# A change to a kernel

A Trainium2 kernel in raw Bass. Each change is traced through the code before it is run; then its result is given, and at the end why.

## The inputs

From the reference program:

~~~python
kernel_name = 'mk_adj_ffn_d1_adj_r2_26b363'
_drawn_inputs = setup_inputs
def setup_inputs(seed: int=0):
    np.random.seed(seed)
    _w = jnp.asarray
    def _rec_inputs():
        import jax
        import jax.numpy as jnp
        _gk = jax.random.key(seed)
        x = -0.0005207 + 1.001 * jax.random.normal(jax.random.fold_in(_gk, 1), (32, 256, 256), jnp.float32)
        _a = jax.random.bernoulli(jax.random.fold_in(_gk, 2), 0.015625, (32, 256, 256))
        adj = _a.astype(jnp.int32)
        return (x, adj)
    x, adj = _rec_inputs()
    def _L0_gnn_setup():
        import jax, jax.numpy as jnp
        import numpy as np
        NEG_INF = -1e+30
        NEG_SLOPE = 0.2
        key = jax.random.key(seed)
        k1, k2, k3, k4, k5 = jax.random.split(key, 5)
        B, N, D, H = (2, 1024, 256, 8)
        k = D // H
        return {'x': jax.random.normal(k1, (B, N, D), dtype=jnp.float32), 'A': jax.random.randint(k2, (B, N, N), 0, 2, dtype=jnp.int32), 'W_proj': jax.random.normal(k3, (D, D), dtype=jnp.float32) * (1.0 / np.sqrt(D)), 'W_att': jax.random.normal(k4, (H, 2 * k), dtype=jnp.float32) * (1.0 / np.sqrt(2 * k)), 'b_att': jax.random.normal(k5, (H,), dtype=jnp.float32) * 0.01}
    _L0_gnn_all = _L0_gnn_setup()
    _L0_gnn_in = {k: v for k, v in _L0_gnn_all.items() if k in ('W_proj', 'W_att', 'b_att')}
    del _L0_gnn_all
    def _L0_ffn_setup():
        import jax, jax.numpy as jnp
        import numpy as np
        B, C, IN_LEN, OUT_LEN, E, TOP_K, N_I = (1, 4096, 256, 256, 8, 2, 16)
        key = jax.random.key(seed)
        ks = jax.random.split(key, 8)
        w = lambda k, shape, sc=0.02: jax.random.normal(k, shape, dtype=jnp.float32) * sc
        return {'x': jax.random.normal(ks[0], (B, C, IN_LEN), dtype=jnp.float32), 'Ins_tk': jax.random.normal(ks[1], (B, N_I, OUT_LEN), dtype=jnp.float32), 'gate_w': w(ks[2], (IN_LEN, E)), 'expert_w': w(ks[3], (E, IN_LEN, OUT_LEN)), 'expert_b': jnp.zeros((E, OUT_LEN), dtype=jnp.float32), 'gamma_w': w(ks[4], (E, OUT_LEN)), 'beta_w': w(ks[5], (E, OUT_LEN, OUT_LEN)), 'rmod_w': w(ks[6], (OUT_LEN, E))}
    _L0_ffn_all = _L0_ffn_setup()
    _L0_ffn_in = {k: v for k, v in _L0_ffn_all.items() if k in ('Ins_tk', 'gate_w', 'expert_w', 'expert_b', 'gamma_w', 'beta_w', 'rmod_w')}
    del _L0_ffn_all
    return {'x': x, 'adj': adj, 'L0_gnn_W_proj': _L0_gnn_in['W_proj'], 'L0_gnn_W_att': _L0_gnn_in['W_att'], 'L0_gnn_b_att': _L0_gnn_in['b_att'], 'L0_ffn_Ins_tk': _L0_ffn_in['Ins_tk'], 'L0_ffn_gate_w': _L0_ffn_in['gate_w'], 'L0_ffn_expert_w': _L0_ffn_in['expert_w'], 'L0_ffn_expert_b': _L0_ffn_in['expert_b'], 'L0_ffn_gamma_w': _L0_ffn_in['gamma_w'], 'L0_ffn_beta_w': _L0_ffn_in['beta_w'], 'L0_ffn_rmod_w': _L0_ffn_in['rmod_w']}
def setup_inputs(seed=0):
    import zlib
    import numpy as np
    out = dict(_drawn_inputs(seed))
    spreads = {'L0_ffn_expert_b': (0.0, 0.8)}
    factors = {'L0_gnn_b_att': 22.269,
     'L0_ffn_Ins_tk': 2.781,
     'L0_ffn_gate_w': 3.451,
     'L0_ffn_expert_w': 8.0,
     'L0_ffn_gamma_w': 8.0,
     'L0_ffn_beta_w': 2.882,
     'L0_ffn_rmod_w': 6.505}
    for name, (base, spread) in spreads.items():
        noise = np.random.default_rng([zlib.crc32(name.encode()), seed]).standard_normal(out[name].shape)
        drawn = base * np.exp(spread * noise) if base else spread * noise
        out[name] = jnp.asarray(drawn.astype(out[name].dtype))
    for name, factor in factors.items():
        out[name] = (out[name] * factor).astype(out[name].dtype)
    return out
~~~

## The kernel

This version passes the check below. Parts that the changes do not touch are left out, as marked.

~~~python
from contextlib import ExitStack
import concourse.bass as bass
from concourse import mybir
F32 = mybir.dt.float32
F32R = mybir.dt.float32r
BF16 = mybir.dt.bfloat16
I32 = mybir.dt.int32
ALU = mybir.AluOpType
ACT = mybir.ActivationFunctionType
AX = mybir.AxisListType
P = 128
EPS = 1e-5
SLOPE = 0.2
MASKED = -1e30
SENTINEL = -3e38
BOUND = 30.0
AR = 2
RING = 8
PARTS = 3
LAG = 5
FILL = 4
def program(nc, x, adj, W_proj, W_att, b_att, ins_tk, gate_w, expert_w, expert_b, gamma_t, beta_w, rmod_w, out):
    G, N, D = x.shape
    H, two_k = W_att.shape
    KH = two_k // 2
    E = gate_w.shape[1]
    NI = ins_tk.shape[1]
    T = N // P
    K = D // P
    HA = 2 * H
    X1 = KH + 1
    assert T == 2 and K == 2 and H * KH == D and D == N and E == 8 and G % 2 == 0
    row_dram = nc.dram_tensor("row_dram", [2, H * N], F32, kind="Internal").ap()
    with ExitStack() as ctx:
        def sb(name, shape, dt=F32):
            return ctx.enter_context(nc.sbuf_tensor(name, shape, dt))
        def bank(name, n=1):
            return ctx.enter_context(nc.psum_tensor(name, [P, 512] if n == 1 else [P, n, 512], F32))
        def sem(name):
            return ctx.enter_context(nc.semaphore(name))
# ... lines 41 to 60 left out
        Q = big[:, :, :, :].rearrange("p k e d -> p (k e d)").bitcast(BF16).rearrange("p (b u h i) -> p b u h i", b=2, u=T, h=H)
# ... lines 62 to 83 left out
        V = Vr[0:E, :]
# ... lines 85 to 89 left out
        xn = sb("xn", [P, T, D])
# ... lines 91 to 107 left out
        arow = sb("arow", [H, N])
# ... lines 109 to 148 left out
        bT, bX, bS = bank("bT"), bank("bX"), bank("bS")
# ... lines 150 to 153 left out
        names = """id_zero id_one eye16 consts w_in att_in small_in exp_in beta_in watt_prod watt_sum wp_hi wp_lo
            insm_mm insm_sb mod_mm mod_sb diag gate_hi gate_lo exp_scaled exp_hi exp_lo bet_mm v_raw v_hi v_lo v_sel v_sb
            wsq_d wsq_mm bnd_max bnd_ok flag_d x_in adj_in"""
        fast_names = """a_stats a_mv a_var a_rstd a_xn a_xT a_hi a_lo a_xp a_ev a_src a_beta a_mb a_mT a_mneg a_rT a_row
            row_out abc_in b_q b_thr b_t b_rho b_xe b_p0 b_r b_p1 b_p2 b_sum b_S b_Sb
            r_mm r_t0 r_n r_e r_ds r_rd r_o r_z r_x1
            c_stats c_mv c_var c_rstd c_xn c_xT c_hi c_lo c_lT c_lTs c_lb c_lg c_m8 c_vals c_lgm c_rep c_sel c_ex c_sum
            c_rec c_es c_cmb c_ch c_cl c_c3 c_cT c_cTs
            d_mm d_dve d_act d_link d_pool f_fin f_out"""
        slow_names = """stats_d mv_d vare_d rstd_d xn_d xT_mm xTh_d xTl_d xp_mm xh_d asrc_d adst_d mask1 mask2
# ... lines 164 to 169 left out
        def held(eng, name, value, const=("id_one", 2)):
            if isinstance(value, int):
                eng.wait_ge(s[name], value)
            else:
                register = eng.to_reg(value)
                eng.wait_ge(s[const[0]], const[1])
                eng.wait_ge(s[name], register)
        def fast_path(eng):
            eng.wait_ge(s["flag_d"], 1)
            return eng.value_load(flag[0:1, 0:1], min_val=0, max_val=1)
        def iterations(eng, body, end=G):
            def graphs(it):
                return [it - i if 0 <= it - i < G else None for i in range(LAG + 1)]
            for it in range(LAG + 1):
                body(it % 2, *graphs(it))
            with eng.Fori(LAG + 1, end, 2) as it:
                body(0, *(it - i for i in range(LAG + 1)))
                body(1, *(it + 1 - i for i in range(LAG + 1)))
            for it in range(end, G + LAG):
                body(it % 2, *graphs(it))
        def following(a):
            return None if a is None or (isinstance(a, int) and a + 1 == G) else a + 1
        block = ctx.enter_context(nc.Block())
        @block.sync
        def _(sp):
            def load_x(g, slot):
                sp.dma_start(x_all[:, slot], x[g].rearrange("(p t) d -> p t d", t=T)).then_inc(s["x_in"], 16)
            def load_adj(g, slot):
                sp.dma_start(adj_ring[:, slot], adj[g].rearrange("(p t) n -> p t n", t=T)).then_inc(s["adj_in"], 16)
            sp.dma_start(Wp[:, :, 0:D], W_proj.rearrange("(k p) o -> p k o", p=P)).then_inc(s["w_in"], 16)
            sp.dma_start(Watt[:, :, :, :].rearrange("p h c k -> p (h c k)"),
                         W_att.rearrange("h k -> (h k)").partition_broadcast(P)).then_inc(s["att_in"], 16)
            sp.dma_start(batt[:, :], b_att.partition_broadcast(P)).then_inc(s["att_in"], 16)
            load_x(0, 0)
            load_adj(0, 0)
            load_x(1, 1)
            sp.dma_start(insr[:, :], ins_tk[0]).then_inc(s["small_in"], 16)
            sp.dma_start(gate[:, :, :], gate_w.rearrange("(k p) e -> p k e", p=P)).then_inc(s["small_in"], 16)
            sp.dma_start(rmod[:, :, :], rmod_w.rearrange("(k p) e -> p k e", p=P)).then_inc(s["small_in"], 16)
            sp.dma_start(gammaT[:, :, :], gamma_t.rearrange("(k p) e -> p k e", p=P)).then_inc(s["small_in"], 16)
            sp.dma_start(expb[:, :], expert_b).then_inc(s["small_in"], 16)
            for k in range(K):
                sp.dma_start(big[:, k], expert_w[:, k * P:(k + 1) * P].rearrange("e p d -> p e d")).then_inc(s["exp_in"], 16)
            for k in range(K):
                sp.dma_start(beta_sb[:, k], beta_w[:, k * P:(k + 1) * P].rearrange("e p d -> p e d")).then_inc(s["beta_in"], 16)
            def body(par, a, b, r, c, d, f):
                if a is not None and not (isinstance(a, int) and a + 2 >= G):
                    sp.wait_ge(s["x_in"], (a + 2) * 16)
                    load_x(a + 2, (a + 2) % RING)
                if a is not None and not (isinstance(a, int) and a + 1 == G):
                    sp.wait_ge(s["adj_in"], (a + 1) * 16)
                    if not isinstance(a, int) or a >= 1:
                        sp.wait_ge(s["a_mb"], a)
                    load_adj(a + 1, 1 - par)
                if a is not None:
                    sp.wait_ge(s["a_row"], a + 1)
                    sp.dma_start(row_dram[par].rearrange("(h i) -> h i", h=H), arow[:, :]).then_inc(s["row_out"], 16)
                    sp.wait_ge(s["row_out"], (a + 1) * 16)
                    sp.dma_start(abc[:, par], row_dram[par].partition_broadcast(P)).then_inc(s["abc_in"], 16)
                if f is not None:
                    sp.wait_ge(s["f_fin"], f + 1)
                    sp.dma_start(out[f].rearrange("(p t) d -> p t d", t=T), acc2[:, 1 - par]).then_inc(s["f_out"], 16)
            with sp.If(fast_path(sp) == 1):
                iterations(sp, body, G - 4)
                sp.wait_ge(s["f_out"], G * 16)
            with sp.Else():
                sp.sem_inc(s["out_d"], 16)
                sp.wait_ge(s["bet_mm"], 1)
                for first, last in ((1, AR), (AR, G)):
                    with sp.Fori(first, last) as g:
                        if first == AR:
                            sp.wait_ge(s["x_in"], g * 16)
                            load_x(g, g)
                        sp.wait_ge(s["w_in"], 16)
                        sp.wait_ge(s["adj_in"], g * 16)
                        if first == AR:
                            sp.wait_ge(s["mask1"], (g - AR + 1) * T)
                        load_adj(g, g % AR)
                with sp.Fori(0, G) as g:
                    sp.wait_ge(s["e_acc"], (g + 1) * T * E)
                    sp.dma_start(out[g].rearrange("(p t) d -> p t d", t=T), acc[:, :, :]).then_inc(s["out_d"], 16)
                sp.wait_ge(s["out_d"], (G + 1) * 16)
        @block.gpsimd
        def _(pool):
# ... lines 254 to 274 left out
            def rsqrt(pre, g, m, v, o):
                held(pool, pre + "_mv", (g + 1) * T)
                pool.tensor_scalar(v[:, :], m[:, :, 1], EPS, 1.0, ALU.add, ALU.mult).then_inc(s[pre + "_var"], 1)
                pool.wait_ge(s[pre + "_var"], g + 1)
                pool.tensor_tensor(o[:, :], v[:, :], mhalf[:, :], ALU.pow).then_inc(s[pre + "_rstd"], 1)
            def expert_scaled():
                pool.wait_ge(s["exp_in"], 16 * K)
                pool.wait_ge(s["mod_sb"], 3)
                for half in range(2):
                    es = slice(half * E // 2, (half + 1) * E // 2)
                    pool.tensor_tensor(big[:, :, es, :], big[:, :, es, :],
                                       gam_all[:, es].unsqueeze(1).unsqueeze(3).broadcast_to([P, K, E // 2, D]), ALU.mult).then_inc(s["exp_scaled"], 1)
            def fold(t, g, q):
                y = ybuf[:, 2 * t:2 * t + 2]
                pool.wait_ge(s["d_act"], g * 4 + 3 + t)
                pool.tensor_tensor(y[:, 0], y[:, 0], y[:, 1], ALU.add).then_inc(s["d_pool"], 1)
                pool.wait_ge(s["d_pool"], g * 4 + 2 * t + 1)
                pool.tensor_tensor(yfold[:, q, t, :], y[:, 0, 0, :], y[:, 0, 1, :], ALU.add).then_inc(s["d_pool"], 1)
            def body(par, a, b, r, c, d, f):
                other = 1 - par
                xe_t = xe[:, :, :, :, :].rearrange("p t h c k -> p t (h c k)")
                def weighed():
                    pool.wait_ge(s["a_ev"], (b + 1) * T)
                    pool.wait_ge(s["a_beta"], b + 1)
                    if not (isinstance(b, int) and b == 0):
                        pool.wait_ge(s["b_p2"], b)
                    pool.tensor_tensor(xe[:, :, :, :, :].rearrange("p t h c k -> p (t h) c k"),
                                       xh1[:, other].rearrange("p t h k -> p (t h) k").unsqueeze(2).broadcast_to([P, T * H, 2, X1]),
                                       beta2[:, :, :, :].rearrange("p t h c -> p (t h) c").unsqueeze(3).broadcast_to([P, T * H, 2, X1]),
                                       ALU.mult).then_inc(s["b_xe"], 1)
                def quotient(t):
                    pool.wait_ge(s["r_rd"], r * T + t + 1)
                    pool.tensor_tensor(oo[:, t, :].rearrange("p (h k) -> p h k", h=H), nn[:, t, :, 0:KH],
                                       rden[:, t, :].unsqueeze(2).broadcast_to([P, H, KH]), ALU.mult).then_inc(s["r_o"], 1)
                if b is not None:
                    weighed()
                if c is not None:
                    rsqrt("c", c, mv2, vare2, rstd2)
                if f is not None:
                    fold(1, f, other)
                if r is not None:
                    quotient(0)
                if b is not None:
                    pool.wait_ge(s["b_p0"], b + 1)
                    pool.tensor_tensor(xe_t, xe_t, xp[:, other, :, 0, :], ALU.subtract).then_inc(s["b_r"], 1)
                    if not (isinstance(b, int) and b == 0):
                        pool.wait_ge(s["b_S"], b)
                    pool.tensor_tensor(xsum[:, :, :], xh1[:, other, 0, :, 0:KH], xh1[:, other, 1, :, 0:KH], ALU.add).then_inc(s["b_sum"], 1)
                if b is not None:
                    pool.wait_ge(s["b_p1"], b + 1)
                    pool.tensor_tensor(xp[:, other, :, 2, :], xe_t, xp[:, other, :, 1, :], ALU.subtract).then_inc(s["b_p2"], 1)
                if r is not None:
                    quotient(1)
                if d is not None:
                    fold(0, d, par)
                if following(a) is not None:
                    if a is not None:
                        pool.wait_ge(s["a_xn"], (a + 1) * T)
                    rsqrt("a", following(a), mv, vare, rstd)
            with pool.If(fast_path(pool) == 1):
# ... lines 335 to 354 left out
        def _(act):
            act.preload_act_table(ACT.Exp)
            def expert_upper():
                for half in range(2):
                    es = slice(half * E // 2, (half + 1) * E // 2)
                    act.wait_ge(s["exp_scaled"], half + 1)
                    for k in range(K):
                        ins = act.activation(Weh[:, k, es, :].rearrange("p e d -> p (e d)"),
                                             big[:, k, es, :].rearrange("p e d -> p (e d)"), ACT.Copy)
                    ins.then_inc(s["exp_hi"], 1)
            def body(par, a, b, r, c, d, f):
                other = 1 - par
                def scaled(k, y):
                    if d is None:
                        return
                    q, t = (k - 1) // T, (k - 1) % T
                    act.wait_ge(s["d_mm"], d * 9 + k + 1)
                    act.wait_ge(s["c_cmb"], d + 1)
                    if not (isinstance(d, int) and d == 0):
                        act.wait_ge(s["d_pool"], (d - 1) * 4 + 2 * (t + 1))
                    for i in range(2):
                        ins = act.activation(ybuf[:, y, i, :], bE[k % 3][:, i * D:(i + 1) * D], ACT.Copy,
                                             scale=cmb2[:, par, t, 2 * q + i:2 * q + i + 1])
                    ins.then_inc(s["d_act"], 1)
                def evacuate(t):
                    act.wait_ge(s["a_xp"], a * T + t + 1)
                    act.activation(xh1[:, par, t, :, 0:KH], bX[:, 0:D].rearrange("p (h k) -> p h k", h=H), ACT.Copy)
                    act.activation(ab[:, par, t, :], bX[:, D:D + HA], ACT.Copy).then_inc(s["a_ev"], 1)
                def part(i, ready):
                    act.wait_ge(s[ready], b + 1)
                    act.activation(xp[:, other, :, i, :], xe[:, :, :, :, :].rearrange("p t h c k -> p t (h c k)"),
                                   ACT.Copy).then_inc(s[f"b_p{i}"], 1)
                def crossings(pair):
                    if b is None:
                        return
                    if pair == 0:
                        act.wait_ge(s["abc_in"], (b + 1) * 16)
                    if not (isinstance(b, int) and b == 0):
                        act.wait_ge(s["b_q"], (b - 1) * 4 + pair + 1)
                    for h in (2 * pair, 2 * pair + 1):
                        for u in range(T):
                            ins = act.activation(tb[:, u, h, :], abc[:, other, h * N:(h + 1) * N], ACT.Identity,
                                                 bias=ab[:, other, u, H + h:H + h + 1])
                    ins.then_inc(s["b_t"], 1)
                if b is not None:
                    if not (isinstance(b, int) and b < 2):
                        act.wait_ge(s["r_t0"], (b - 1) * T)
                    act.wait_ge(s["a_src"], b + 1)
# ... lines 403 to 405 left out
                if a is not None:
                    act.wait_ge(s["a_xT"], a + 1)
                    act.activation(xTh[:, :, :, :].rearrange("p k t n -> p (k t n)"), bT[:, :], ACT.Copy).then_inc(s["a_hi"], 1)
                if b is not None:
                    part(0, "b_xe")
                scaled(1, 0)
                scaled(2, 2)
                if a is not None:
                    evacuate(0)
                if c is not None:
                    act.wait_ge(s["c_xT"], c + 1)
                    act.activation(fTh[:, other].rearrange("p k t n -> p (k t n)"), bT[:, :], ACT.Copy).then_inc(s["c_hi"], 1)
                crossings(1)
                if a is not None:
                    evacuate(1)
                if b is not None:
                    part(1, "b_r")
                if c is not None:
                    act.wait_ge(s["c_lT"], c + 1)
                    act.activation(lgT[:, :], bS[0:E, 0:N], ACT.Copy).then_inc(s["c_lTs"], 1)
                if a is not None:
                    act.wait_ge(s["a_ev"], (a + 1) * T)
                    act.activation(beta2[:, :, :, 0], ab[:, par, :, H:HA], ACT.Exp)
                    act.activation(beta2[:, :, :, 1], ab[:, par, :, H:HA], ACT.Exp, scale=SLOPE).then_inc(s["a_beta"], 1)
                crossings(2)
                if c is not None:
                    act.wait_ge(s["c_lgm"], c + 1)
                    act.activation(ex[:, :, :].rearrange("p t e -> p (t e)"), lgm[:, :, :].rearrange("p t e -> p (t e)"),
                                   ACT.Exp).then_inc(s["c_ex"], 1)
                if a is not None:
                    act.wait_ge(s["a_rT"], a + 1)
                    if not (isinstance(a, int) and a == 0):
                        act.wait_ge(s["row_out"], a * 16)
                    act.activation(arow[:, :], bS[0:H, 0:N], ACT.Copy).then_inc(s["a_row"], 1)
                if b is not None:
                    act.wait_ge(s["b_S"], b + 1)
                    act.activation(sbc[:, other, :], bX[:, 0:D], ACT.Copy).then_inc(s["b_Sb"], 1)
                crossings(3)
                if a is not None:
                    act.wait_ge(s["a_mT"], a + 1)
                    act.activation(mtn[:, par].rearrange("p u i -> p (u i)"), bS[:, 0:N].bitcast(BF16), ACT.Copy,
                                   scale=-1.0).then_inc(s["a_mneg"], 1)
                scaled(5, 1)
                if c is not None:
                    act.wait_ge(s["c_cT"], c + 1)
                    act.activation(cT3[:, other].rearrange("e t n -> e (t n)"), bS[0:3 * E, 0:N], ACT.Copy).then_inc(s["c_cTs"], 1)
                scaled(8, 3)
                if isinstance(a, int) and a == 0:
                    expert_upper()
            with act.If(fast_path(act) == 1):
                iterations(act, body)
            with act.Else():
                expert_upper()
                with act.Fori(0, G) as g:
                    act.wait_ge(s["xT_mm"], g + 1)
                    act.activation(xTh[:, :, :, :].rearrange("p k t n -> p (k t n)"), pT[:, :], ACT.Copy).then_inc(s["xTh_d"], 1)
                    act.wait_ge(s["xp_mm"], (g + 1))
                    for t, bk in enumerate((pA, pB)):
                        act.activation(xh[:, t, :], bk[:, 0:D], ACT.Copy).then_inc(s["xh_d"], 1)
                    for n in range(T * H):
                        act.wait_ge(s["l_d"], g * T * H + n + 1)
                        act.activation(prob[:, :], lsc[:, :], ACT.Exp, bias=rmax[:, 3:4], accum_out=psum_row[:, :]).then_inc(s["prob_d"], 1)
                        act.wait_ge(s["pT_mm"], g * T * H + n + 1)
                        act.activation(probT[:, :, :].rearrange("p t n -> p (t n)"), pT[:, 0:N], ACT.Copy).then_inc(s["pT_d"], 1)
                with act.Fori(0, G) as g:
                    act.wait_ge(s["fxT_mm"], g + 1)
                    act.activation(xTh[:, :, :, :].rearrange("p k t n -> p (k t n)"), pT[:, :], ACT.Copy).then_inc(s["fxTh_d"], 1)
                    for t in range(T):
                        act.wait_ge(s["nmx_d"], g * T + t + 1)
                        act.activation(ex[:, t, :], lg[:, t, 0:E], ACT.Exp, bias=nmx[:, t:t + 1], accum_out=exs[:, t:t + 1]).then_inc(s["ex_d"], 1)
                    act.wait_ge(s["cT_mm"], g + 1)
                    act.activation(cT[:, :, :].rearrange("e t n -> e (t n)"), pB[0:E, 0:N], ACT.Copy).then_inc(s["cT_d"], 1)
        @block.vector
        def _(dve):
# ... lines 480 to 508 left out
            dve.wait_ge(s["insm_mm"], 1)
            dve.tensor_copy(insm[:, :], bS[:, 0:K]).then_inc(s["insm_sb"], 1)
            dve.wait_ge(s["mod_mm"], 1)
            dve.tensor_copy(gam_all[:, :], bS[:, 16:16 + E]).then_inc(s["mod_sb"], 1)
            dve.tensor_copy(rgam[:, :], bS[:, 32:32 + E]).then_inc(s["mod_sb"], 1)
            dve.tensor_copy(gam_col[:, :], bS[0:E, 48:49]).then_inc(s["mod_sb"], 1)
            dve.wait_ge(s["mod_sb"], 3)
            dve.wait_ge(s["id_one"], 4)
# ... lines 517 to 521 left out
            def expert_lower(half):
                es = slice(half * E // 2, (half + 1) * E // 2)
                dve.wait_ge(s["exp_hi"], half + 1)
                dve.tensor_tensor(Wel[:, :, es, :], big[:, :, es, :], Weh[:, :, es, :].bitcast(F32), ALU.subtract).then_inc(s["exp_lo"], 1)
            def v_rows():
                dve.wait_ge(s["bet_mm"], 1)
                dve.tensor_copy(Vr[:, :], bE[0][0:3 * E, 0:D]).then_inc(s["v_raw"], 1)
                dve.wait_ge(s["v_raw"], 1)
                dve.tensor_copy(Vh[:, :], Vr[:, :]).then_inc(s["v_hi"], 1)
                dve.wait_ge(s["v_hi"], 1)
                dve.tensor_tensor(Vl[:, :], Vr[:, :], Vh[:, :].bitcast(F32), ALU.subtract).then_inc(s["v_lo"], 1)
                dve.wait_ge(s["v_lo"], 1)
                dve.tensor_scalar(Vl[:, :], Vl[:, :], rowsel[:, 1:2], None, ALU.mult).then_inc(s["v_sel"], 1)
                dve.wait_ge(s["v_sel"], 1)
                dve.scalar_tensor_tensor(V3[:, :], Vh[:, :].bitcast(F32), rowsel[:, 0:1], Vl[:, :], ALU.mult, ALU.add).then_inc(s["v_sb"], 1)
            def moments(t, g, ready, rows, st, pre):
                held(dve, ready, rows)
                dve.bn_stats(st[:, t, :], x_all[:, g % RING, t, :]).then_inc(s[pre + "_stats"], 1)
            def mean_variance(g, st, m, pre):
                held(dve, pre + "_stats", (g + 1) * T)
                for t in range(T):
                    dve.bn_aggr(m[:, t, :], st[:, t, :]).then_inc(s[pre + "_mv"], 1)
            def body(par, a, b, r, c, d, f):
                other = 1 - par
                def targets(pair):
                    if b is None:
                        return
                    dve.wait_ge(s["b_t"], b * 4 + pair + 1)
                    dve.wait_ge(s["b_thr"], b + 1)
                    dve.tensor_tensor(Q[:, other, :, 2 * pair:2 * pair + 2, :], tb[:, :, 2 * pair:2 * pair + 2, :],
                                      thr[:, :, :].unsqueeze(2).broadcast_to([P, T, 2, N]), ALU.is_le).then_inc(s["b_q"], 1)
                def expert(k, half, number, before):
                    if d is None:
                        return
                    q, t = (k - 1) // T, (k - 1) % T
                    if half == 0:
                        dve.wait_ge(s["d_mm"], d * 9 + k + 1)
                        dve.wait_ge(s["d_dve"], d * 5 + before)
                    else:
                        dve.wait_ge(s["d_link"], d * 4 + number - 1)
                    dve.scalar_tensor_tensor(acc2[:, par, t, :], bE[k % 3][:, half * D:(half + 1) * D],
                                             cmb2[:, par, t, 2 * q + half:2 * q + half + 1], acc2[:, par, t, :], ALU.mult,
                                             ALU.add).then_inc(s["d_dve" if half else "d_link"], 1)
                sums = bR[:, :, 0:H * X1].rearrange("p f (h c) -> p f h c", c=2 * X1)
                def scaled_sums(t):
                    if r is None:
                        return
                    dve.wait_ge(s["r_mm"], r * T + t + 1)
                    dve.wait_ge(s["b_rho"], r + 1)
                    dve.tensor_tensor(nt[:, t].rearrange("p (f h) k -> p f h k", f=2), sums[:, :, :, 0:X1],
                                      rho[:, par, t, :].rearrange("p (f h) -> p f h", f=2).unsqueeze(3).broadcast_to([P, 2, H // 2, X1]),
                                      ALU.mult).then_inc(s["r_t0"], 1)
                def row_sums(t):
                    if r is None:
                        return
                    dve.wait_ge(s["r_t0"], r * T + t + 1)
                    dve.tensor_tensor(nn[:, t].rearrange("p (f h) k -> p f h k", f=2), sums[:, :, :, X1:2 * X1],
                                      nt[:, t].rearrange("p (f h) k -> p f h k", f=2), ALU.subtract).then_inc(s["r_n"], 1)
                def empty_rows(t):
                    if r is None:
                        return
                    dve.wait_ge(s["r_n"], r * T + t + 1)
                    dve.tensor_scalar(emp[:, t, :], nn[:, t, 0, KH:X1], 0.0, None, ALU.is_equal).then_inc(s["r_e"], 1)
                def denominators(t):
                    if r is None:
                        return
                    dve.wait_ge(s["r_e"], r * T + t + 1)
                    dve.tensor_scalar(dsum[:, t, :], nn[:, t, :, KH], emp[:, t, :], None, ALU.add).then_inc(s["r_ds"], 1)
                def row_weights(t):
                    if r is None:
                        return
                    dve.wait_ge(s["r_ds"], r * T + t + 1)
                    dve.reciprocal(rden[:, t, :], dsum[:, t, :]).then_inc(s["r_rd"], 1)
                def with_mean(t):
                    if r is None:
                        return
                    dve.wait_ge(s["r_o"], r * T + t + 1)
                    dve.wait_ge(s["b_Sb"], r + 1)
                    dve.scalar_tensor_tensor(oo[:, t, :], sbc[:, par, :], emp[:, t, :], oo[:, t, :], ALU.mult, ALU.add).then_inc(s["r_z"], 1)
                def row_out(t):
                    if r is None:
                        return
                    dve.wait_ge(s["r_z"], r * T + t + 1)
                    dve.scalar_tensor_tensor(x_all[:, r % RING, t, :], oo[:, t, :], 0.0, x_all[:, r % RING, t, :], ALU.max,
                                             ALU.add).then_inc(s["r_x1"], 1)
                def normalise(t, g, to, m, rs, pre):
                    if g is None:
                        return
                    if t == 0:
                        dve.wait_ge(s[pre + "_rstd"], g + 1)
                    dve.tensor_scalar(to[:, t, :], x_all[:, g % RING, t, :], m[:, t, 0:1], rs[:, t:t + 1], ALU.subtract,
                                      ALU.mult).then_inc(s[pre + "_xn"], 1)
                def lower(g, hi, lo, pre):
                    dve.wait_ge(s[pre + "_hi"], g + 1)
                    dve.tensor_tensor(lo.rearrange("p k t n -> p (k t n)"), bT[:, :],
                                      hi.rearrange("p k t n -> p (k t n)").bitcast(F32), ALU.subtract).then_inc(s[pre + "_lo"], 1)
                def neighbour_mask():
                    dve.wait_ge(s["adj_in"], (a + 1) * 16)
                    for t in range(T):
                        ins = dve.tensor_scalar(mb[:, t], adj_ring[:, par, t, :].rearrange("p (q u) -> p u q", u=T), 0, None, ALU.is_gt)
                    ins.then_inc(s["a_mb"], 1)
                def source_terms():
                    dve.wait_ge(s["a_ev"], (a + 1) * T)
                    dve.tensor_tensor(asrc2[:, par], ab[:, par, :, 0:H], batt[:, :].unsqueeze(1).broadcast_to([P, T, H]),
                                      ALU.add).then_inc(s["a_src"], 1)
                def base():
                    dve.wait_ge(s["d_mm"], d * 9 + 1)
                    if not (isinstance(d, int) and d <= 1):
                        dve.wait_ge(s["f_out"], (d - 1) * 16)
                    dve.tensor_tensor(acc2[:, par], bE[0][:, :].rearrange("p (t d) -> p t d", t=T), x_all[:, d % RING],
                                      ALU.add).then_inc(s["d_dve"], 1)
                def router_logits():
                    if c is None:
                        return
                    dve.wait_ge(s["c_lb"], c + 1)
                    dve.tensor_tensor(lg[:, :, 0:E], bS[:, 0:T * E].rearrange("p (t e) -> p t e", t=T),
                                      rgam[:, :].unsqueeze(1).broadcast_to([P, T, E]), ALU.add).then_inc(s["c_lg"], 1)
                def best():
                    if c is None:
                        return
                    held(dve, "c_lg", c + 1)
                    for t in range(T):
                        dve.max(m8[:, t, :], lg[:, t, 0:E]).then_inc(s["c_m8"], 1)
                def shifted():
                    if c is None:
                        return
                    dve.wait_ge(s["c_m8"], (c + 1) * T)
                    dve.tensor_tensor(lgm[:, :, :], lg[:, :, 0:E], m8[:, :, 0:1].broadcast_to([P, T, E]), ALU.subtract).then_inc(s["c_lgm"], 1)
                    dve.tensor_copy(vals[:, :, 0:2], m8[:, :, 0:2]).then_inc(s["c_vals"], 1)
                def without_best():
                    if c is None:
                        return
                    held(dve, "c_vals", c + 1)
                    for t in range(T):
                        dve.match_replace(rep[:, t, 0:14], vals[:, t, :], lg[:, t, 0:14], SENTINEL).then_inc(s["c_rep"], 1)
                def selection():
                    if c is None:
                        return
                    dve.wait_ge(s["c_rep"], (c + 1) * T)
                    dve.tensor_tensor(sel[:, :, :], rep[:, :, 0:E], lg[:, :, 0:E], ALU.not_equal).then_inc(s["c_sel"], 1)
                    dve.wait_ge(s["c_ex"], c + 1)
                    dve.tensor_reduce(exs[:, :], ex[:, :, :], AX.X, ALU.add).then_inc(s["c_sum"], 1)
                    dve.wait_ge(s["c_sel"], c + 1)
                    dve.tensor_tensor(exsel[:, :, :], ex[:, :, :], sel[:, :, :], ALU.mult).then_inc(s["c_es"], 1)
                def over_sum():
                    if c is None:
                        return
                    dve.wait_ge(s["c_sum"], c + 1)
                    dve.reciprocal(rex[:, :], exs[:, :]).then_inc(s["c_rec"], 1)
                def combine():
                    if c is None:
                        return
                    dve.wait_ge(s["c_es"], c + 1)
                    dve.wait_ge(s["c_rec"], c + 1)
                    dve.tensor_tensor(cmb2[:, other], exsel[:, :, :], rex[:, :].unsqueeze(2).broadcast_to([P, T, E]),
                                      ALU.mult).then_inc(s["c_cmb"], 1)
                def weights_upper():
                    if c is None:
                        return
                    dve.wait_ge(s["c_cmb"], c + 1)
                    dve.tensor_copy(c3[:, :, 0, :].bitcast(F32R), cmb2[:, other]).then_inc(s["c_ch"], 1)
                def weights_lower():
                    if c is None:
                        return
                    dve.wait_ge(s["c_ch"], c + 1)
                    dve.tensor_tensor(c3[:, :, 1, :], cmb2[:, other], c3[:, :, 0, :], ALU.subtract).then_inc(s["c_cl"], 1)
                    dve.tensor_copy(c3[:, :, 2, :], c3[:, :, 0, :]).then_inc(s["c_c3"], 1)
                for t in range(T):
                    normalise(t, a, xn, mv, rstd, "a")
                if b is not None:
                    dve.wait_ge(s["a_mneg"], b + 1)
                    if not (isinstance(b, int) and b == 0):
                        dve.wait_ge(s["b_q"], b * 4)
                    dve.tensor_scalar(thr[:, :, :], mtn[:, other], 1.0, SENTINEL, ALU.add, ALU.mult).then_inc(s["b_thr"], 1)
# ... lines 696 to 700 left out
                if c is not None:
                    mean_variance(c, stats2, mv2, "c")
                if d is not None:
                    base()
                if a is not None:
                    lower(a, xTh[:, :, :, :], xTl[:, :, :, :], "a")
                scaled_sums(0)
                normalise(0, c, xf, mv2, rstd2, "c")
                row_sums(0)
                normalise(1, c, xf, mv2, rstd2, "c")
                empty_rows(0)
                targets(0)
                denominators(0)
                row_weights(0)
                if f is not None:
                    dve.wait_ge(s["d_pool"], (f + 1) * 4)
                    dve.wait_ge(s["d_dve"], (f + 1) * 5)
                    dve.tensor_tensor(acc2[:, other], acc2[:, other], yfold[:, other], ALU.add).then_inc(s["f_fin"], 1)
                if c is not None:
                    lower(c, fTh[:, other], fTl[:, other], "c")
                with_mean(0)
                expert(3, 0, 2, 1)
                row_out(0)
                expert(3, 1, 2, 1)
                targets(1)
                if a is not None:
                    source_terms()
                router_logits()
                expert(4, 0, 3, 1)
                best()
                expert(4, 1, 3, 1)
                shifted()
                scaled_sums(1)
                without_best()
                row_sums(1)
                selection()
                empty_rows(1)
                over_sum()
# ... lines 739 to 742 left out
                if following(a) is not None:
                    if a is not None:
                        held(dve, "a_xn", (a + 1) * T)
                    moments(0, following(a), "x_in", (following(a) + 1) * 16, stats, "a")
                weights_upper()
# ... lines 748 to 751 left out
                expert(6, 0, 4, 3)
                row_out(1)
                targets(3)
                if following(a) is not None:
# ... lines 756 to 758 left out
                expert(7, 1, 5, 2)
                if isinstance(a, int) and a == 0:
                    expert_lower(0)
                    expert_lower(1)
# ... lines 763 to 876 left out
        def _(pe):
# ... lines 878 to 910 left out
            def body(par, a, b, r, c, d, f):
                other = 1 - par
                def three(out, hi, lo, whi, wlo, first=True, last=True):
                    for k in range(K):
                        for i, (p, w) in enumerate(((hi, whi), (hi, wlo), (lo, whi))):
                            mm = pe.matmul(out, p(k), w(k), start=k == 0 and i == 0, stop=k == K - 1 and i == 2)
                    return mm
                def chunk(k):
                    if d is None:
                        return
                    freed = {0: ("d_dve", 4, 1), 1: ("d_dve", 5, 1), 2: ("d_act", 4, 1), 3: ("d_dve", 1, 0),
                             4: ("d_act", 1, 0), 5: ("d_act", 2, 0), 6: ("d_dve", 2, 0), 7: ("d_dve", 3, 0), 8: ("d_act", 3, 0)}
                    name, count, back = freed[k]
                    if not (back and isinstance(d, int) and d == 0):
                        pe.wait_ge(s[name], (d - back) * (5 if name == "d_dve" else 4) + count)
                    if k == 0:
                        if isinstance(d, int) and d == 0:
                            pe.wait_ge(s["v_sb"], 1)
                            pe.wait_ge(s["exp_lo"], 2)
                        held(pe, "c_cTs", d + 1)
                        for t in range(T):
                            mm = pe.matmul(bE[0][:, t * D:(t + 1) * D], cT3[:, par, t, :], V3[:, :], start=True, stop=True)
                    else:
                        q, t = (k - 1) // T, (k - 1) % T
                        if k == 1:
                            pe.wait_ge(s["c_lo"], d + 1)
                        mm = three(bE[k % 3][:, :], lambda j: fTh[:, par, j, t, :], lambda j: fTl[:, par, j, t, :],
                                   lambda j: Weh[:, j, 2 * q:2 * q + 2, :].rearrange("p e d -> p (e d)"),
                                   lambda j: Wel[:, j, 2 * q:2 * q + 2, :].rearrange("p e d -> p (e d)"))
                    mm.then_inc(s["d_mm"], 1)
                def neighbours(t, half):
                    if r is None:
                        return
                    if t == 0 and half == 0:
                        pe.wait_ge(s["b_q"], (r + 1) * 4)
                        pe.wait_ge(s["b_p2"], r + 1)
                    if half == 0 and not (isinstance(r, int) and r * T + t == 0):
                        pe.wait_ge(s["r_n"], r * T + t)
                    for h in range(H // 2 * half, H // 2 * (half + 1)):
                        at = h % (H // 2) * 2 * X1
                        for u in range(T):
                            for i in range(PARTS):
                                pe.matmul(bR[:, half, at:at + 2 * X1], Q[:, par, u, h, t * P:(t + 1) * P],
                                          xp[:, par, u, i, h * 2 * X1:(h + 1) * 2 * X1],
                                          start=at + u + i == 0, stop=False, skip_group_check=True)
                    for u in range(T):
                        for i in range(PARTS):
                            mm = pe.matmul(bR[:, half, 0:H * X1].rearrange("p (h c) -> p h c", c=2 * X1)[:, :, 0:X1],
                                           mtn[:, par, u, t * P:(t + 1) * P],
                                           xp[:, par, u, i, half * H * X1:(half + 1) * H * X1].rearrange("p (h c) -> p h c", c=2 * X1)[:, :, 0:X1],
                                           start=False, stop=u == T - 1 and i == PARTS - 1, skip_group_check=True)
                    if half == 1:
                        mm.then_inc(s["r_mm"], 1)
                def projection(t):
                    three(bX[:, 0:D + HA], lambda k: xTh[:, k, t, :], lambda k: xTl[:, k, t, :],
                          lambda k: Wph[:, k, :], lambda k: Wpl[:, k, :]).then_inc(s["a_xp"], 1)
                def turn(to, g, rows, ready, done):
                    pe.wait_ge(s[ready], (g + 1) * T)
                    for k in range(K):
                        for t in range(T):
                            mm = pe.transpose(to[:, (k * T + t) * P:(k * T + t + 1) * P], rows[:, t, k * P:(k + 1) * P], ident[:, :])
                    mm.then_inc(s[done], 1)
                def mask_turned():
                    pe.wait_ge(s["a_mb"], a + 1)
                    pe.wait_ge(s["a_row"], a + 1)
                    for u in range(T):
                        for t in range(T):
                            mm = pe.transpose(bS[:, 0:N].bitcast(BF16)[:, (u * T + t) * P:(u * T + t + 1) * P], mb[:, t, u, :], ident16[:, :])
                    mm.then_inc(s["a_mT"], 1)
                def logits():
                    if not (isinstance(c, int) and c == 0):
                        pe.wait_ge(s["c_cTs"], c)
                    else:
                        pe.wait_ge(s["a_mneg"], a)
                    if isinstance(c, int) and c == 0:
                        pe.wait_ge(s["gate_lo"], 1)
                    pe.wait_ge(s["c_lo"], c + 1)
                    three(bS[0:E, 0:N], lambda k: gateh[:, k, :], lambda k: gatel[:, k, :],
                          lambda k: fTh[:, other, k].rearrange("p t n -> p (t n)"),
                          lambda k: fTl[:, other, k].rearrange("p t n -> p (t n)")).then_inc(s["c_lT"], 1)
                def source_rows():
                    pe.wait_ge(s["a_src"], a + 1)
                    if c is not None:
                        held(pe, "c_lg", c + 1)
                    elif a:
                        pe.wait_ge(s["a_mneg"], a)
                    for t in range(T):
                        mm = pe.transpose(bS[0:H, t * P:(t + 1) * P], asrc2[:, par, t, :], ident[:, :])
                    mm.then_inc(s["a_rT"], 1)
                def node_mean():
                    if a is not None:
                        pe.wait_ge(s["a_ev"], (a + 1) * T)
                    pe.wait_ge(s["b_sum"], b + 1)
                    pe.matmul(bX[:, 0:D].rearrange("p (h k) -> p h k", h=H), mean_w[:, :], xsum[:, :, :],
                              start=True, stop=True).then_inc(s["b_S"], 1)
                neighbours(0, 0)
                chunk(0)
                neighbours(0, 1)
                if a is not None:
                    if c is not None and not (isinstance(c, int) and c == 0):
                        pe.wait_ge(s["c_lo"], c)
                    turn(bT, a, xn, "a_xn", "a_xT")
                chunk(1)
                chunk(2)
                if a is not None:
                    pe.wait_ge(s["a_lo"], a + 1)
                    if not (isinstance(a, int) and a <= 1):
                        pe.wait_ge(s["b_Sb"], a - 1)
                    projection(0)
                if c is not None:
                    turn(bT, c, xf, "c_xn", "c_xT")
                chunk(3)
                if a is not None:
                    pe.wait_ge(s["a_ev"], a * T + 1)
                    projection(1)
                neighbours(1, 0)
                if c is not None:
                    logits()
                chunk(4)
                if c is not None:
                    held(pe, "c_lTs", c + 1)
                    for t in range(T):
                        mm = pe.transpose(bS[:, t * E:(t + 1) * E], lgT[:, t * P:(t + 1) * P], ident[0:E, 0:E])
                    mm.then_inc(s["c_lb"], 1)
                neighbours(1, 1)
                if a is not None:
                    source_rows()
                if b is not None:
                    node_mean()
                chunk(5)
                if a is not None:
                    mask_turned()
                chunk(6)
                chunk(7)
                if c is not None:
                    if a is not None:
                        held(pe, "a_mneg", a + 1)
                    held(pe, "c_c3", c + 1)
                    for t in range(T):
                        mm = pe.transpose(bS[0:3 * E, t * P:(t + 1) * P], c3[:, t].rearrange("p a b -> p (a b)"), ident[:, :])
                    mm.then_inc(s["c_cT"], 1)
                chunk(8)
                if isinstance(a, int) and a < FILL:
                    v_rows(a)
            with pe.If(fast_path(pe) == 1):
                iterations(pe, body)
            with pe.Else():
# ... lines 1058 to 1060 left out
                with pe.Fori(0, G) as g:
                    pe.wait_ge(s["xn_d"], (g + 1) * T)
                    for k in range(K):
                        for t in range(T):
                            mm = pe.transpose(pT[:, (k * T + t) * P:(k * T + t + 1) * P], xn[:, t, k * P:(k + 1) * P], ident[:, :])
                    mm.then_inc(s["xT_mm"], 1)
                    pe.wait_ge(s["xTl_d"], g + 1)
                    for t, bk in enumerate((pA, pB)):
                        for k in range(K):
                            for i, (a, b) in enumerate(((xTh, Wph), (xTh, Wpl), (xTl, Wph))):
                                mm = pe.matmul(bk[:, 0:D + HA], a[:, k, t, :], b[:, k, :], start=k == 0 and i == 0, stop=k == K - 1 and i == 2)
                    mm.then_inc(s["xp_mm"], 1)
                    pe.wait_ge(s["adst_d"], (g + 1) * T)
# ... lines 1074 to 1121 left out
_INS = ["x", "adj", "L0_gnn_W_proj", "L0_gnn_W_att", "L0_gnn_b_att", "L0_ffn_Ins_tk", "L0_ffn_gate_w",
        "L0_ffn_expert_w", "L0_ffn_expert_b", "L0_ffn_gamma_w", "L0_ffn_beta_w", "L0_ffn_rmod_w"]
def kernel(**inputs):
# ... lines 1125 to 1129 left out
    for name in _INS:
# ... lines 1131 to 1133 left out
        args.append(nc.dram_tensor(f"in_{name}", a.shape, mybir.dt.from_np(a.dtype), kind="ExternalInput").ap())
    out = nc.dram_tensor("out", arrays["in_x"].shape, F32, kind="ExternalOutput").ap()
# ... lines 1136 to 1139 left out
~~~

## The check

Each version is built for the chip and then run in the instruction-level simulator with its race detector on. The run must end, and the outputs must be finite and agree with the reference within bounds. A version can fail by a data race, a semaphore race, a deadlock, NaN or inf, wrong values, a read of memory that it has not written, or a refusal by the build. The simulator fills memory that was never written with NaN and refuses most reads of bytes that still belong to an earlier tile.

## Change 1, to the kernel above

~~~diff
--- before.py
+++ after.py
@@ -189,6 +189,8 @@
                 body(it % 2, *graphs(it))
         def following(a):
             return None if a is None or (isinstance(a, int) and a + 1 == G) else a + 1
+        def filling(a):
+            return isinstance(a, int) and a < LAG
         block = ctx.enter_context(nc.Block())
         @block.sync
         def _(sp):
@@ -384,6 +386,11 @@
                     act.wait_ge(s[ready], b + 1)
                     act.activation(xp[:, other, :, i, :], xe[:, :, :, :, :].rearrange("p t h c k -> p t (h c k)"),
                                    ACT.Copy).then_inc(s[f"b_p{i}"], 1)
+                def source_row():
+                    act.wait_ge(s["a_rT"], a + 1)
+                    if not (isinstance(a, int) and a == 0):
+                        act.wait_ge(s["row_out"], a * 16)
+                    act.activation(arow[:, :], bS[0:H, 0:N], ACT.Copy).then_inc(s["a_row"], 1)
                 def crossings(pair):
                     if b is None:
                         return
@@ -427,16 +434,15 @@
                     act.wait_ge(s["a_ev"], (a + 1) * T)
                     act.activation(beta2[:, :, :, 0], ab[:, par, :, H:HA], ACT.Exp)
                     act.activation(beta2[:, :, :, 1], ab[:, par, :, H:HA], ACT.Exp, scale=SLOPE).then_inc(s["a_beta"], 1)
+                if filling(a):
+                    source_row()
                 crossings(2)
                 if c is not None:
                     act.wait_ge(s["c_lgm"], c + 1)
                     act.activation(ex[:, :, :].rearrange("p t e -> p (t e)"), lgm[:, :, :].rearrange("p t e -> p (t e)"),
                                    ACT.Exp).then_inc(s["c_ex"], 1)
-                if a is not None:
-                    act.wait_ge(s["a_rT"], a + 1)
-                    if not (isinstance(a, int) and a == 0):
-                        act.wait_ge(s["row_out"], a * 16)
-                    act.activation(arow[:, :], bS[0:H, 0:N], ACT.Copy).then_inc(s["a_row"], 1)
+                if a is not None and not filling(a):
+                    source_row()
                 if b is not None:
                     act.wait_ge(s["b_S"], b + 1)
                     act.activation(sbc[:, other, :], bX[:, 0:D], ACT.Copy).then_inc(s["b_Sb"], 1)
@@ -710,6 +716,8 @@
                 normalise(1, c, xf, mv2, rstd2, "c")
                 empty_rows(0)
                 targets(0)
+                if filling(a):
+                    source_terms()
                 denominators(0)
                 row_weights(0)
                 if f is not None:
@@ -723,7 +731,7 @@
                 row_out(0)
                 expert(3, 1, 2, 1)
                 targets(1)
-                if a is not None:
+                if a is not None and not filling(a):
                     source_terms()
                 router_logits()
                 expert(4, 0, 3, 1)
@@ -970,18 +978,24 @@
                         for t in range(T):
                             mm = pe.transpose(to[:, (k * T + t) * P:(k * T + t + 1) * P], rows[:, t, k * P:(k + 1) * P], ident[:, :])
                     mm.then_inc(s[done], 1)
+                def turn_tokens():
+                    if c is not None and not (isinstance(c, int) and c == 0):
+                        pe.wait_ge(s["c_lo"], c)
+                    turn(bT, a, xn, "a_xn", "a_xT")
                 def mask_turned():
                     pe.wait_ge(s["a_mb"], a + 1)
+                    if filling(a) and c is not None:
+                        pe.wait_ge(s["c_lg"], c + 1)
                     pe.wait_ge(s["a_row"], a + 1)
                     for u in range(T):
                         for t in range(T):
                             mm = pe.transpose(bS[:, 0:N].bitcast(BF16)[:, (u * T + t) * P:(u * T + t + 1) * P], mb[:, t, u, :], ident16[:, :])
                     mm.then_inc(s["a_mT"], 1)
                 def logits():
-                    if not (isinstance(c, int) and c == 0):
+                    if filling(a):
+                        pe.wait_ge(s["a_row"], a + 1)
+                    elif not (isinstance(c, int) and c == 0):
                         pe.wait_ge(s["c_cTs"], c)
-                    else:
-                        pe.wait_ge(s["a_mneg"], a)
                     if isinstance(c, int) and c == 0:
                         pe.wait_ge(s["gate_lo"], 1)
                     pe.wait_ge(s["c_lo"], c + 1)
@@ -990,7 +1004,9 @@
                           lambda k: fTl[:, other, k].rearrange("p t n -> p (t n)")).then_inc(s["c_lT"], 1)
                 def source_rows():
                     pe.wait_ge(s["a_src"], a + 1)
-                    if c is not None:
+                    if filling(a) and c is not None and c >= 1:
+                        pe.wait_ge(s["c_cTs"], c)
+                    elif c is not None and not filling(a):
                         held(pe, "c_lg", c + 1)
                     elif a:
                         pe.wait_ge(s["a_mneg"], a)
@@ -1003,13 +1019,13 @@
                     pe.wait_ge(s["b_sum"], b + 1)
                     pe.matmul(bX[:, 0:D].rearrange("p (h k) -> p h k", h=H), mean_w[:, :], xsum[:, :, :],
                               start=True, stop=True).then_inc(s["b_S"], 1)
+                if filling(a):
+                    turn_tokens()
                 neighbours(0, 0)
                 chunk(0)
                 neighbours(0, 1)
-                if a is not None:
-                    if c is not None and not (isinstance(c, int) and c == 0):
-                        pe.wait_ge(s["c_lo"], c)
-                    turn(bT, a, xn, "a_xn", "a_xT")
+                if a is not None and not filling(a):
+                    turn_tokens()
                 chunk(1)
                 chunk(2)
                 if a is not None:
@@ -1023,6 +1039,8 @@
                 if a is not None:
                     pe.wait_ge(s["a_ev"], a * T + 1)
                     projection(1)
+                if filling(a):
+                    source_rows()
                 neighbours(1, 0)
                 if c is not None:
                     logits()
@@ -1033,7 +1051,7 @@
                         mm = pe.transpose(bS[:, t * E:(t + 1) * E], lgT[:, t * P:(t + 1) * P], ident[0:E, 0:E])
                     mm.then_inc(s["c_lb"], 1)
                 neighbours(1, 1)
-                if a is not None:
+                if a is not None and not filling(a):
                     source_rows()
                 if b is not None:
                     node_mean()
~~~

### Trace

1. The hunks, in the diff's order.
   - `filling(a)` is true for a Python integer `a < LAG`, so for 0 to 4.
   - ACT: the `arow` copy out of `bS` becomes `source_row()` (waits on `a_rT` and `row_out`, increments `a_row`). While filling it is called after the `a_beta` exponentials, ahead of `crossings(2)`; otherwise in its old place.
   - DVE: `source_terms()` (reads `ab`, writes `asrc2`, increments `a_src`) moves up while filling, to just after `targets(0)`.
   - PE: `turn_tokens()` wraps the turn into `bT`, and moves ahead of `neighbours(0, 0)` while filling.
   - PE: `mask_turned` gains a wait on `c_lg` while filling with `c` present.
   - PE: `logits` waits on `a_row >= a + 1` while filling, and loses the `a_mneg` wait for `c == 0`.
   - PE: `source_rows` takes other waits on `bS`, and while filling moves to just after `projection(1)`, ahead of `logits`.

2. Which trips are affected. `iterations` runs `for it in range(LAG + 1)` with Python integers, so `it` 0 to 5 are static, with a = it, b = it-1, r = it-2, c = it-3, d = it-4, f = it-5. Filling covers `it` 0 to 4. `c` is None until `it` = 3, where a=3, b=2, r=1, c=0. At `it` = 4, a=4 and c=1. At `it` = 5, a=5 is not filling; inside the `Fori`, `a` is not an integer and the old order holds. The trailing trips have large or None `a`.

3. `turn_tokens` on early trips: can it overwrite `bT` while the previous graph is being read? At `it` = 1, PE has already passed `pe.wait_ge(s["a_lo"], a + 1)` with value 1 before `projection(0)` of trip 0. The DVE subtraction that gives `a_lo` itself follows `a_hi`, so both readers are done. At `it` = 4, `c_lo >= 1` covers the turn for c=0. The `a_xn` wait inside `turn` still stands before the transposes. The move closes.

4. `source_terms` on early trips: does DVE wait for something behind it? It waits on `a_ev >= (a + 1) * T`, which ACT gives in `evacuate(1)`. Before that ACT needs `a_hi`, `part(0)` on `b_xe`, `scaled`, `c_hi` and `crossings(1)`. `crossings(1)` waits on `b_q` of the preceding graph. `c_hi` needs `c_xT`, whose rows DVE has normalised above `targets(0)`. Lines 403 to 405 are left out, and presumably carry `crossings(0)`; nothing printed there makes a circle with this move.

5. `source_rows` and `bS` at trips 0 to 2, with c None. At a=0 no `bS` wait remains, but `a_src` comes from DVE after its set-up copies of `bS` in that queue, with `mod_sb >= 3` waited for. At a=1 and 2, `a_mneg >= a` means ACT has finished reading the previous mask transpose. `mask_turned` still waits on `a_row >= a + 1`. At a=0, ACT reaches `source_row()` after `evacuate(1)` and `a_beta`; PE does `source_rows` after `projection(1)`, and nothing in PE above that asks for `a_row`. These trips run through.

6. Trip `it` = 3 is the first with both `filling(a)` and `c`. PE order: `projection(1)`, `source_rows()`, `neighbours(1, 0)`, `logits()`. In `source_rows`, c=0, so `c >= 1` is false, the second branch needs `not filling(a)`, and the third gives `a_mneg >= 3`, met by graph 2. The transposes raise `a_rT` to 4. In `logits`, the new line `pe.wait_ge(s["a_row"], a + 1)` asks for `a_row >= 4`. PE stays there until ACT has copied `arow` for graph 3. The purpose is plain: `bS[0:H, 0:N]` must be read before logits replace it.

7. Does ACT reach that copy without needing the logits? The printed ACT order after `part(1, "b_r")` is:
   - `act.wait_ge(s["c_lT"], c + 1)` and the copy `lgT[:, :] <- bS[0:E, 0:N]`, under `if c is not None`;
   - the `a_ev` wait and the two `beta2` exponentials;
   - `if filling(a): source_row()`.

   With c=0 the first item asks for `c_lT >= 1`. The only printed increment of `c_lT` is the `.then_inc(s["c_lT"], 1)` on the `three(...)` in `logits`, which stands after the `a_row` wait. `source_row()` is later in the same ACT stream.

8. Can another increment satisfy either side? `a_row` is raised once per graph, in `source_row`. Trips 0, 1 and 2 bring it to 3. The fourth belongs to a=3 and is behind ACT's `c_lT` wait. `c_lT` starts at zero for c=0, with no earlier logits to raise it. The Trainium skill's PSUM page calls the ScalarE queue strict FIFO and says matmuls start and complete in program order; its pull-ahead concerns LDWEIGHTS only. Neither engine can pass its wait. So PE waits for ACT and ACT waits for PE, on every schedule. DVE then stalls on `c_lb`, and SP on `a_row >= 4`.

9. Is this code reached? The fast path is chosen by `flag`, whose computation is partly left out. The constants suggest the usual inputs meet `BOUND`, and the change edits only that path. Were the slow path taken, nothing edited would execute.

10. Remaining places. The `c_lg` wait in `mask_turned` and the `c_cTs` wait at a=4 are met only beyond the stalled point. No new operand form, buffer or bank is introduced; `c_lg` on PE takes the plain `wait_ge` with integers.

11. Weighing: trips 0 to 2 show no fault. At `it` = 3 the pair `a_row >= 4` on PE and `c_lT >= 1` on ACT is a closed circle, independent of timing and ahead of any possible later fault. The forecast is a hang, the only reservation being the unprinted flag computation.

Verdict before the run: it deadlocks (chance of passing: 3 in 100).

### Result

The version deadlocked.

~~~text
DeadlockException: Deadlock detected!
simulate(): machine quiescent with 14 timeline(s) still parked — deadlock:
  Core 0: PE waits for ACT, ACT waits for PE.
  The program has branches, so an instruction said to be still to come may never run.
  Core 0: PE is stuck at I-4207 (EventSemaphore, just before kernel.py:924): a_row (Sem152) is 3 and must be >= 4. ACT I-944 (Activation, kernel.py:393) would add 1, but comes 4 instructions after I-938, where ACT is stuck; 20 more instructions would add to it.
  Core 0: ACT is stuck at I-938 (Activation, kernel.py:432): c_lT (Sem184) is 0 a
~~~

## Trying a fix

Steps 6 to 8 found this fault. PE stops at `a_row` 3, needing 4, in `logits`; ACT I-944, four instructions past I-938, would supply it. ACT I-938 waits with `c_lT` at 0, where the message is cut. The moved `source_row()` must precede that wait on ACT.

~~~diff
--- before.py
+++ after.py
@@ -428,4 +428,6 @@
                 if b is not None:
                     part(1, "b_r")
+                if filling(a):
+                    source_row()
                 if c is not None:
                     act.wait_ge(s["c_lT"], c + 1)
@@ -435,6 +437,4 @@
                     act.activation(beta2[:, :, :, 0], ab[:, par, :, H:HA], ACT.Exp)
                     act.activation(beta2[:, :, :, 1], ab[:, par, :, H:HA], ACT.Exp, scale=SLOPE).then_inc(s["a_beta"], 1)
-                if filling(a):
-                    source_row()
                 crossings(2)
                 if c is not None:
~~~

While filling, ACT now copies `arow` after `evacuate(1)` and `part(1, "b_r")`, before asking for `c_lT`. PE raises `a_rT` before its `a_row` wait, and DVE needs only `a_ev` for `a_src`, so the circle opens. Counts and `bS` ordering stay: source rows, logits, mask, weights. The exponentials now follow the copy, which needs no `a_beta`. The residual risk is a second wait hidden in left-out lines; passing is likely. Chance of passing: 86 in 100.

The patched version passed the check.

The run confirms that the circle between PE and ACT is open and that no second fault hid behind it in the simulator; the patched version was not run on a chip. The patch cures the fault: the early `arow` copy stays and no wait is dropped. It gives up only the place after the exponentials: while filling, `a_beta` now comes behind ACT's waits on `a_rT` and `row_out`.

## Why change 1 failed

The rule is that an in-order engine cannot reach an increment placed behind its own wait, if that wait is served only from beyond the other engine's wait for that increment. It comes from the order of the code, with the strict ScalarE queue that step 8 takes from the Trainium skill.

Before the change, `logits()` asked, for the use of `bS`, only for `c_cTs` or `a_mneg` of earlier graphs, and `source_rows()` wrote `bS` after the logits had been read, behind `c_lg`.

A chip would hang too (not run): the code puts each increment behind its own engine's wait for the other.

The trace in hindsight. The forecast before the run was right, and steps 6 to 8 decided it.

Step 4 rested on left-out lines with "presumably carry `crossings(0)`", and step 9 on a guess that `flag` selects the fast path. The result settles step 9, since the stuck instructions are those of that path. Step 4's doubt is settled for the patched version only as far as its clean run goes. No second fault showed.

To carry over. When a semaphore wait is added on one engine or its producer is moved on another, list the waits that precede the producer in its own in-order stream, at every trip whose set of stages differs, and check that none needs what follows the new wait.
